# A change to a kernel

A Trainium2 kernel in raw Bass. Each change is traced through the code before it is run; then its result is given, and at the end why.

## The inputs

From the reference program:

~~~python
kernel_name = 'mk_lm_tower_d1_tok_ids768_r4_114790'
~~~

The reference program's inputs, by name, type and shape:

~~~text
x: int32 [4, 512]
L0_tok_tables: float32 [8, 4096, 24]
L0_tok_ln_scale: float32 [192]
L0_tok_ln_bias: float32 [192]
L0_attn_qkv_w: float32 [576, 192]
L0_attn_qkv_b: float32 [576]
L0_attn_proj_w: float32 [192, 192]
L0_attn_proj_b: float32 [192]
L0_ffn_gate_w: float32 [8, 192]
L0_ffn_w1: float32 [8, 192, 768]
L0_ffn_b1: float32 [8, 768]
L0_ffn_w2: float32 [8, 768, 192]
L0_ffn_b2: float32 [8, 192]
~~~

## The kernel

This version passes the check below. Parts that the changes do not touch are left out, as marked.

~~~python
from collections import Counter
from contextlib import ExitStack
import concourse.bass as bass
from concourse import mybir
F32 = mybir.dt.float32
BF16 = mybir.dt.bfloat16
I32 = mybir.dt.int32
U32 = mybir.dt.uint32
ALU = mybir.AluOpType
ACT = mybir.ActivationFunctionType
AX_X = mybir.AxisListType.X
P = 128
B, N, C = 4, 512, 192
NH, D = 12, 16
BUCKETS = 4096
CT = N // P
TILES = B * CT
KC, KW = 2, 96
GH = 4
GB = NH // GH
NG = B * GB
GC = GH * D
Q_PARTS, K_PARTS = "HMHMHL", "HHMMLH"
Q_ORDER, K_ORDER = (0, 2, 4, 1, 3, 5), (0, 1, 5, 2, 3, 4)
SD = len(Q_PARTS) * D
SLOTS = (4, 2)
UG = 2 * GH
VW = D + 1
E, HID = 8, 768
HC = HID // P
TOPK = 2
NBLK = (B * N * TOPK) // P + E - 1
DUMP = B * N
QSCALE = D ** -0.5
SIM_SCALE = 10.0
RING = 6
PRING = 12
XRING = 4
AHEAD = 8
LOOP_END = 32
W1W = HID + HID // 2
HB = HC // 2
OFF_C, OFF_E = 11, 54
PROJ = ("q_proj", "k_proj", "c_proj")
NORM = ("stats", "moments", "rstd")
IN_NORMS = [("embed_norm", x) for x in (*NORM, "centre", "affine")] + [("attn_stats", x) for x in NORM]
def schedule():
    ev = []
    def at(t, rank, kind, *args):
        ev.append((t, rank, kind, args))
    for b in range(B):
        a = GB * UG * b
        first, last = b == 0, b == B - 1
        for i, (norm, part) in enumerate(IN_NORMS):
            at({0: -9, 1: -3 + i / 10}.get(b, a - 40 + i * 1.25), 1, norm, b, part)
        at(-8 if first else a - 21, 0, "attn_norm", b)
        for j in range(2):
            h = j / 2
            at(-7 + h if first else a - 16.5 + h, 0, "x_transpose", b, j)
            at(-4 + h if first else a - 11 + j, 0, "v_proj", b, j)
        for i, kind in enumerate(PROJ):
            at(-6 + i if first else a - 15 + 1.25 * i, 0, kind, b)
            at(-5.7 + i if first else a - 14 + 1.25 * i, 1, "mid", kind, b)
        d = a + GB * UG - UG + OFF_C + UG + 4.25
        f = a + GB * UG - UG + OFF_E + UG + 5
        for j in range(2):
            h = j / 2
            at(d + h, 6, "o_transpose", b, 0, j)
            at(d + 1.5 + 2 * h, 6, "proj_norm", b, j)
            at(d + (3.5 if last else 8) + h, 6, "t_transpose", b, j)
            at(d + (4 if last else 8.75) + h, 6, "mid", "t_transpose", b, j)
            at(f + h, 6, "o_transpose", b, 1, j)
            at(f + 2.25 + h, 6, "proj_out", b, j)
            at(f + 9 + h, 6, "gate_transpose", b, j)
        at(d + 2.6 if last else d + 2.8, 6, "unit_tokens", b, "squares")
        at(f + 3, 6, "out_norm", b, "stats")
        at(f + 3.5, 6, "out_norm", b, "moments")
        at(d + 2.7 if last else d + 3.2, 6, "unit_tokens", b, "rstd")
        at(f + 4, 6, "out_norm", b, "rstd")
        at(d + 2.8 if last else d + 5, 6, "unit_tokens", b, "scale")
        at(f + 5.3, 6, "out_norm", b, "apply")
        at(f + 12, 6, "gate_logits", b)
    for g in range(NG):
        a = UG * g
        b = g // GB
        ready = GB * UG * b + GB * UG - UG + OFF_C + UG + 4.5 + (4.6 if b == B - 1 else 8.4)
        for r in range(len(Q_PARTS)):
            if g == 0:
                at(-4.7 if r < 3 else -3.2, 1, "load_qk", g, r)
            else:
                at(-3 + g if g < GB else a - (12.5 if g % GB else 8) + r / 2, 1, "load_qk", g, r)
            at(max(ready, a + OFF_E - 8) + r / 2, 7, "load_sim", g, r)
        for q in range(UG):
            for j in range(2):
                at(a + q + j / 2, 2, "max_unit", g, q, j)
                at(a + OFF_C + q + j / 2 - 0.25, 3, "exp_unit", g, q, j)
                at(a + OFF_E + q + j / 2, 4, "sim_unit", g, q, j)
            at(a + OFF_E + q + 1.25, 0, "mask", g, q)
        at(a + UG + 0.25, 5, "max_row", g)
        for c in range(CT):
            at(a + OFF_C + 4 + 2 * c, 5, "pv", g, c, 0)
            at(a + OFF_E + 4 + 2 * c, 5, "pv", g, c, 1)
        at(a + OFF_C + UG + 2, 1, "save", g, 0)
        at(a + OFF_E + UG + 2.75, 1, "save", g, 1)
        at(a + OFF_C + UG + 3.25, 5, "normalise", g, 0)
        at(a + OFF_E + UG + 4, 5, "normalise", g, 1)
    ev.sort(key=lambda e: (e[0], e[1]))
    return [(kind, args) for _, _, kind, args in ev]
PLACE = {
    ('embed_norm', 'stats'): (
        0, 10, 60, 179),
    ('embed_norm', 'moments'): (
        1, 16, 65, 207),
    ('embed_norm', 'rstd'): (
        2, 27, 72, 231),
    ('embed_norm', 'centre'): (
        3, 34, 82, 233),
    ('load_qk',): (
        4, 5, 6, 12, 15, 17, 19, 20, 21, 22, 23, 25, 28, 29, 30, 31, 32, 42, 104, 111, 112, 113, 120, 123, 124, 132,
        136, 137, 143, 158, 174, 181, 185, 186, 189, 194, 246, 251, 265, 271, 274, 280, 287, 292, 293, 297, 302, 304,
        342, 348, 351, 352, 356, 362, 429, 483, 491, 497, 505, 511, 522, 523, 527, 538, 546, 560, 616, 617, 623, 631,
        639, 640),
    ('embed_norm', 'affine'): (
        7, 37, 91, 245),
    ('attn_stats', 'stats'): (
        8, 38, 96, 260),
    ('attn_stats', 'moments'): (
        9, 41, 108, 266),
    ('attn_stats', 'rstd'): (
        11, 44, 148, 272),
    ('attn_norm',): (
        13, 45, 175, 344),
    ('x_transpose',): (
        14, 18, 53, 64, 205, 212, 377, 384),
    ('q_proj',): (
        24, 67, 218, 399),
    ('mid', 'q_proj'): (
        26, 74, 224, 418),
    ('k_proj',): (
        33, 71, 222, 412),
    ('c_proj',): (
        35, 80, 234, 416),
    ('mid', 'k_proj'): (
        36, 78, 226, 421),
    ('v_proj',): (
        39, 43, 84, 92, 242, 249, 504, 514),
    ('mid', 'c_proj'): (
        40, 89, 241, 434),
    ('max_unit',): (
        46, 47, 48, 49, 50, 51, 52, 54, 55, 56, 57, 58, 59, 61, 62, 63, 66, 68, 69, 73, 75, 76, 77, 79, 81, 86, 87,
        90, 94, 97, 99, 101, 105, 107, 110, 116, 119, 122, 127, 128, 131, 134, 139, 140, 145, 146, 150, 152, 155, 157,
        161, 162, 167, 168, 171, 173, 178, 180, 184, 188, 193, 197, 199, 201, 203, 208, 209, 210, 217, 220, 223, 227,
        230, 232, 239, 240, 247, 252, 254, 257, 259, 263, 269, 273, 278, 282, 286, 289, 291, 296, 299, 301, 308, 310,
        313, 318, 320, 322, 327, 331, 335, 338, 339, 346, 350, 354, 357, 358, 363, 367, 372, 376, 383, 387, 392, 395,
        402, 406, 409, 415, 422, 426, 432, 433, 442, 445, 451, 454, 462, 466, 471, 476, 482, 488, 495, 500, 509, 516,
        521, 528, 534, 537, 545, 550, 557, 563, 573, 577, 582, 586, 589, 594, 599, 601, 608, 612, 621, 626, 633, 637,
        645, 648, 655, 658, 663, 666, 672, 675, 678, 680, 693, 694, 707, 708, 714, 717, 725, 729, 737, 744, 749, 753,
        759, 764, 770, 773, 780, 784, 789, 791, 798, 804),
    ('max_row',): (
        70, 115, 164, 216, 268, 326, 393, 486, 572, 656, 736, 820),
    ('exp_unit',): (
        83, 85, 88, 93, 95, 98, 100, 103, 106, 109, 114, 118, 121, 125, 126, 130, 133, 135, 138, 144, 147, 149, 151,
        154, 156, 160, 163, 166, 169, 170, 172, 177, 182, 183, 187, 192, 195, 196, 200, 204, 206, 213, 214, 215, 219,
        221, 225, 229, 235, 237, 238, 244, 248, 253, 255, 258, 262, 267, 275, 276, 279, 284, 288, 290, 295, 300, 303,
        307, 309, 311, 315, 319, 321, 325, 330, 334, 337, 343, 345, 349, 353, 355, 359, 364, 366, 371, 375, 379, 390,
        398, 400, 401, 405, 411, 414, 423, 425, 431, 436, 441, 444, 450, 453, 461, 465, 470, 477, 481, 487, 494, 499,
        512, 515, 520, 526, 533, 542, 544, 549, 555, 562, 568, 576, 581, 585, 592, 593, 597, 600, 606, 611, 619, 625,
        632, 635, 644, 647, 653, 654, 662, 664, 671, 674, 679, 685, 690, 692, 700, 705, 713, 716, 723, 732, 735, 743,
        746, 752, 758, 761, 769, 772, 778, 781, 786, 794, 797, 803, 808, 812, 814, 817, 828, 831, 833, 837, 841, 845,
        850, 853, 858, 862, 867, 868, 873, 875, 880, 886, 887, 891, 893, 898, 901),
    ('pv', 0): (
        102, 117, 129, 141, 153, 165, 176, 190, 202, 211, 228, 236, 256, 270, 285, 305, 317, 332, 347, 361, 378, 396,
        417, 437, 455, 489, 503, 529, 551, 578, 595, 614, 641, 659, 676, 697, 720, 739, 760, 785, 790, 827, 838, 854,
        870, 884, 897, 911),
    ('save', 0): (
# ... lines 176 to 239 left out
def group(kind, args):
    if kind == "pv":
        return kind, args[2]
    if kind in ("save", "normalise", "o_transpose"):
        return kind, args[1]
    if kind == "mid":
        return kind, args[0]
    return (kind, *(a for a in args[1:] if isinstance(a, str)))
def order():
    ev = [None] * sum(len(places) for places in PLACE.values())
    seen = Counter()
    for kind, args in schedule():
        name = group(kind, args)
        ev[PLACE[name][seen[name]]] = (kind, args)
        seen[name] += 1
    return ev
EVENTS = order()
PSUM_KINDS = ("x_transpose", *PROJ, "v_proj", "max_unit", "max_row", "exp_unit", "normalise",
              "o_transpose", "proj_norm", "t_transpose", "sim_unit", "proj_out", "gate_transpose", "gate_logits")
UNIT = {ev: k for k, ev in enumerate(e for e in EVENTS if e[0] in PSUM_KINDS)}
SPLIT = {ev: k for k, ev in enumerate(e for e in EVENTS if e[0] in (*PROJ, "t_transpose"))}
def unit(kind, *args):
    return UNIT[(kind, args)]
def build(nc, ids, table, ln_scale, ln_bias, qkv_wt, qkv_b, proj_wt, proj_b, proj_wt_n, proj_b_n, gate_wt, w1, b1, w2, b2, out):
    ctx = ExitStack()
    with ctx:
        def sb(name, shape, dt=F32):
            return ctx.enter_context(nc.sbuf_tensor(name, shape, dt))
        def sem(name):
            return ctx.enter_context(nc.semaphore(name))
        x2_rows = nc.dram_tensor("x2_rows", (B * N, 2 * P), F32).ap()
        ident = sb("ident", [P, P])
        ids_sb = sb("ids_sb", [P, TILES], I32)
        rows_sb = sb("rows_sb", [P, TILES], I32)
        H = sb("H", [P, TILES, C])
        X = sb("X", [P, CT, C])
# ... lines 276 to 290 left out
        LG = sb("LG", [P, TILES, E])
# ... lines 292 to 294 left out
        def carve(arena, pos, free):
            v = arena[:, pos[0]:pos[0] + free]
            pos[0] += free
            return v
        P1 = carve(arena1, at1, PRING * N).rearrange("p (s n) -> p s n", s=PRING)
        XT = carve(arena1, at1, KC * N).rearrange("p (k n) -> p k n", k=KC)
        WQKV = carve(arena1, at1, KC * 3 * C).rearrange("p (k m) -> p k m", k=KC)
        PART = N // 2
        arena3 = sb("arena3", [P, 15 * PART + 2 * KC * N])
        PARTS = {nm: arena3[:, i * PART:(i + 1) * PART].bitcast(BF16)
                 for i, nm in enumerate(r + part for r in ("q", "k", "c", "t0", "t1") for part in "HML")}
        RESTS = 2 * KC
        REST = [arena3[:, 15 * PART + i * N:15 * PART + (i + 1) * N] for i in range(RESTS)]
        late_stacks = [sb(f"late_stacks{i}", [P, GH * N], BF16)[:, :] for i in range(SLOTS[0] + 1)]
        QS = [[carve(arena1, at1, GH * N // 2)[0:SD + 2].bitcast(BF16).rearrange("p (h n) -> p h n", h=GH) if i < 3
               else late_stacks[4][0:SD + 2].rearrange("p (h n) -> p h n", h=GH) for i in range(SLOTS[0])],
              [sb(f"QS1_{i}", [SD, GH, N], BF16)[:, :, :] for i in range(SLOTS[1])]]
        KS = [[late_stacks[i][0:SD + 2].rearrange("p (h n) -> p h n", h=GH) for i in range(SLOTS[0])],
# ... lines 313 to 318 left out
        V = [carve(arena2, at2, CT * NH * VW).rearrange("p (c h w) -> p c h w", c=CT, h=NH) for _ in range(B)]
        P2 = carve(arena2, at2, PRING * N).rearrange("p (s n) -> p s n", s=PRING)
        ACCS = carve(arena2, at2, 2 * N).rearrange("p (s n) -> p s n", s=2)
        O = [sb(f"O{ps}", [P, CT, C]) for ps in range(2)]
        OT = sb("OT", [P, KC, N])
        b1_sb = sb("b1_sb", [P, E, HC])
        xg_sb = sb("xg_sb", [P, XRING, 2 * P])
        T = sb("T", [P, CT, C])
        SQ = sb("SQ", [P, CT, C])
        PW = sb("PW", [KW + 1, KC, C])
        PWN = sb("PWN", [KW + 1, KC, C])
        GT = sb("GT", [KW, KC, E])
        MX = sb("MX", [P, 2, 4 * GH])
        MRH = sb("MRH", [4 * GH, 2, P], BF16)
        MRM = sb("MRM", [4 * GH, 2, P], BF16)
# ... lines 334 to 363 left out
        NQ = TOPK * TILES
        HQ = NQ // 2
# ... lines 366 to 383 left out
        HT = [v.rearrange("p (k t) -> p k t", k=HC) for v in (*(carve(arena3, at3, HID) for _ in range(2)),
# ... lines 385 to 387 left out
        XG = [xg_sb[:, i, :] for i in range(XRING)]
        XGT = [OT[:, :, i * P:(i + 1) * P] for i in range(2)]
        Y = [T[:, 2 + i, :] for i in range(2)]
        psum = ctx.enter_context(nc.psum_tensor("psum", [P, 8, N], F32))
        acc = [psum[:, 6, :], psum[:, 7, :]]
        def slot(k):
            return psum[:, k % RING, :]
        by_expert = psum[:, 6, 0:E * (TILES + 1)].rearrange("p (e t) -> p e t", e=E)
        def slot_tiles(k):
            return psum[:, k % RING, 0:2 * C].rearrange("p (c d) -> p c d", c=2)
        hid_ps = [[psum[:, 2 * i + hc // HB, hc % HB * P:(hc % HB + 1) * P] for hc in range(HC)] for i in range(2)]
        xgt_ps = [psum[:, 4 + i, 0:KC * P].rearrange("p (k t) -> p k t", k=KC) for i in range(2)]
        y_ps = [psum[:, 6 + i, 0:C] for i in range(2)]
        ids_in, lnw_in, wqkv_in, pw_in, gt_in = (sem(s) for s in ("ids_in", "lnw_in", "wqkv_in", "pw_in", "gt_in"))
        ident_set, consts_set, ones_set, stack_ones_set, rows_ready = (
            sem(x) for x in ("ident_set", "consts_set", "ones_set", "stack_ones_set", "rows_ready"))
        gathered = [sem(f"gathered0_{c}") for c in range(CT)] + [sem(f"gathered{b}") for b in range(1, B)]
        filled = [sem(f"psum_filled{s}") for s in range(RING)]
        freed = [sem(f"psum_freed{s}") for s in range(RING)]
        hi_written, mid_written, lo_written, row_hi = (sem(x) for x in ("hi_written", "mid_written", "lo_written", "row_hi"))
        x_ready = sem("x_ready")
# ... lines 409 to 434 left out
        def wait_filled(e, k):
            e.wait_ge(filled[k % RING], k // RING + 1)
        def wait_consumed(e, k):
            e.wait_ge(freed[k % RING], k // RING + 1)
        def split_of(kind, args):
            return f"t{args[1]}" if kind == "t_transpose" else kind[0]
        def split_source(role, g):
            kind = "t_transpose" if role == "T" else "c_proj" if g % GB == 2 else f"{role.lower()}_proj"
            return kind, ((g // GB, 1 if g % GB == 2 else 0) if role == "T" else (g // GB,))
        def part_rows(role, part, g):
            source = split_source(role, g)
            half = g % GB if g % GB < 2 else int(role != "Q")
            return PARTS[split_of(*source) + part][GC * half:GC * half + GC, :]
        LOADS = 16 * len(Q_PARTS)
        def lo_part(eng, kind, *args):
            n = SPLIT[(kind, args)]
            part = split_of(kind, args)
            eng.wait_ge(mid_written, n + 1)
            eng.tensor_tensor(PARTS[part + "L"], REST[n % RESTS], PARTS[part + "M"], ALU.subtract).then_inc(lo_written, 1)
        def load_part(eng, g, r, ps, dst, role, parts, done):
            n = SPLIT[split_source(role, g)]
            eng.wait_ge({"H": hi_written, "M": mid_written, "L": lo_written}[parts[r]], n + 1)
            last_reader = ("exp_unit", "sim_unit")[ps]
            if g >= SLOTS[ps]:
                wait_filled(eng, unit(last_reader, g - SLOTS[ps], UG - 1, 1))
            eng.dma_start(dst[g % SLOTS[ps]][r * D:(r + 1) * D, :, :].rearrange("d h n -> d (h n)"),
                          part_rows(role, parts[r], g)).then_inc(done[g % SLOTS[ps]], 16)
        def wait_past(e, s_, v):
            if not isinstance(v, int) or v > 0:
                e.wait_ge(s_, v)
        def over_pairs(eng, step):
            for j in range(0, XRING, 2):
                step(j, j)
            with eng.Fori(1, LOOP_END // XRING) as turn_no:
                for r in range(0, XRING, 2):
                    step(XRING * turn_no + r, r)
            for j in range(LOOP_END, NBLK, 2):
                step(j, j % XRING)
        def pair(j):
            return [j + h for h in range(2) if not isinstance(j, int) or j + h < NBLK]
        with nc.Block() as block:
            @block.sync
            def _(sp):
                sp.dma_start(ids_sb[:, :].rearrange("p (b c) -> p b c", b=B),
                             ids.rearrange("b (p c) -> p b c", c=CT)).then_inc(ids_in, 16)
                sp.dma_start(scale_b[:, :], ln_scale.partition_broadcast(P)).then_inc(lnw_in, 16)
                sp.dma_start(bias_b[:, :], ln_bias.partition_broadcast(P)).then_inc(lnw_in, 16)
                sp.dma_start(WQKV[0:KW], qkv_wt.rearrange("(k p) m -> p k m", k=KC)).then_inc(wqkv_in, 16)
                sp.dma_start(WQKV[KW:KW + 1, 0, :], qkv_b.unsqueeze(0)).then_inc(wqkv_in, 16)
                sp.dma_start(PW[0:KW], proj_wt.rearrange("(k p) m -> p k m", k=KC)).then_inc(pw_in, 16)
                sp.dma_start(PW[KW:KW + 1, 0, :], proj_b.unsqueeze(0)).then_inc(pw_in, 16)
                sp.dma_start(PWN[0:KW], proj_wt_n.rearrange("(k p) m -> p k m", k=KC)).then_inc(pw_in, 16)
                sp.dma_start(PWN[KW:KW + 1, 0, :], proj_b_n.unsqueeze(0)).then_inc(pw_in, 16)
                sp.dma_start(b1_sb[:, :, :], b1).then_inc(b1_in, 16)
                sp.dma_start(GT[:, :, :], gate_wt.rearrange("(k p) e -> p k e", k=KC)).then_inc(gt_in, 16)
                for kind, args in EVENTS:
                    if kind == "load_qk":
                        g, r = args
                        load_part(sp, g, Q_ORDER[r], 0, QS[0], "Q", Q_PARTS, qk_loaded["q"])
                    elif kind == "max_row":
                        g, = args
                        wait_consumed(sp, unit("max_row", g))
                        for r, m in enumerate((MRH, MRM)):
                            sp.dma_start(QS[0][g % SLOTS[0]][SD + r:SD + r + 1, :, :].rearrange("o h n -> o (h n)"),
                                         m[:, g % 2, :]).then_inc(row_loaded[g % SLOTS[0]], 16)
                    elif kind == "load_sim":
                        g, r = args
                        load_part(sp, g, Q_ORDER[r], 1, QS[1], "T", Q_PARTS, sim_loaded["q"])
                        if args == (NG - 1, len(Q_PARTS) - 1):
                            sp.wait_ge(pv_done[0], CT * NG)
                            for e in range(E):
                                sp.dma_start(w1_sb[:, e, 0:HID], w1[e, 0:P, :]).then_inc(w1_in, 16)
                            for h in range(2):
                                sp.dma_start(w1_sb[h * P // 2:(h + 1) * P // 2, :, HID:W1W],
                                             w1[:, P:C, h * HID // 2:(h + 1) * HID // 2].rearrange("e p h -> p e h")).then_inc(w1_in, 16)
                            sp.wait_ge(zeros_set, 1)
                            for i in range(2):
                                sp.dma_start(out[DUMP + i * P:DUMP + (i + 1) * P, :], zeros[:, :]).then_inc(dump_in, 16)
                    elif kind == "normalise" and args == (NG - 1, 1):
                        wait_filled(sp, unit("normalise", NG - 1, 1))
                        sp.wait_ge(pv_done[0], CT * NG)
                        for e in range(E):
                            sp.dma_start(w2_sb[:, e], w2[e].rearrange("(k p) d -> p k d", p=P)).then_inc(w2_in, 16)
                    elif kind == "out_norm" and args[1] == "apply":
                        b = args[0]
                        sp.wait_ge(x2_ready, b + 1)
                        rows, tiles = x2_rows.rearrange("(p t) d -> p t d", t=TILES), slice(CT * b, CT * (b + 1))
                        sp.dma_start(rows[:, tiles, 0:C], X2[:, :, :]).then_inc(x2_stored, 16)
                        sp.dma_start(rows[:, tiles, C:2 * P], X2[:, :, P:C]).then_inc(x2_stored, 16)
                        sp.dma_start(out[0:B * N, :].rearrange("(p t) d -> p t d", t=TILES)[:, tiles, :],
                                     H[:, tiles, :]).then_inc(h_stored, 16)
                sp.wait_ge(lists_ready, 1)
                sp.dma_start(b2_b, b2.partition_broadcast(P)).then_inc(b2_in, 16)
                for i in range(2):
                    sp.wait_ge(scattered[i], 16 * ((NBLK + 1 - i) // 2))
            @block.gpsimd
            def _(pool):
                pool.memset(ident[:, :], 0.0).then_inc(pool_step, 1)
                pool.wait_ge(pool_step, 1)
                pool.affine_select(out=ident[:, :], in_=ident[:, :], compare_op=ALU.not_equal, fill=1.0, base=0,
                                   pattern=[[-1, P]], channel_multiplier=1).then_inc(ident_set, 1)
                pool.wait_ge(rows_ready, 1)
                def look_up(b):
                    for t in range(CT * b, CT * (b + 1)):
                        pool.indirect_dma_start(H[:, t, :], None, table,
                                                bass.IndirectOffsetOnAxis(ap=rows_sb[:, t:t + 1], axis=0)
                                                ).then_inc(gathered[t] if b == 0 else gathered[CT + b - 1], 16)
# ... lines 542 to 578 left out
                def gather(j):
                    if j >= XRING:
                        pool.wait_ge(xgt_filled, j - XRING + 1)
                    pool.indirect_dma_start(XG[j % XRING], None, x2_rows,
                                            bass.IndirectOffsetOnAxis(ap=slot_token[:, j:j + 1], axis=0)
                                            ).then_inc(xg_loaded[j % XRING], 16)
# ... lines 585 to 600 left out
            def _(act):
                logs = [0]
                def inverse_root(dst, log, src, eps):
                    act.activation(log, src, ACT.Ln, bias=eps).then_inc(log_done, 1)
                    logs[0] += 1
                    act.wait_ge(log_done, logs[0])
                    return act.activation(dst, log, ACT.Exp, scale=-0.5)
                act.preload_act_table_set("natural_log_exp_and_others")
                act.wait_ge(eps_set, 1)
                for kind, args in EVENTS:
# ... lines 611 to 638 left out
                    k = unit(kind, *args)
                    done = freed[k % RING]
                    s = slot(k)
                    if kind == "x_transpose":
                        b, j = args
# ... lines 644 to 702 left out
                def step(j0, r0):
                    for h, j in enumerate(pair(j0)):
                        e = act.value_load(blk_expert[0:1, bass.ds(j, 1)], min_val=0, max_val=E - 1)
                        act.wait_ge(hid_filled, j + 1)
                        wait_past(act, y_filled, j - XRING + 1)
                        for hc in range(HC):
                            last = act.activation(HT[r0 + h][:, hc, :], hid_ps[h][hc], ACT.Gelu,
                                                  bias=b1_sb[:, bass.ds(e, 1), hc:hc + 1].rearrange("p o h -> p (o h)"))
                        last.then_inc(hid_done, 1)
# ... lines 712 to 715 left out
            def _(dve):
                steps = [0]
                def link(ins):
                    steps[0] += 1
                    ins.then_inc(dve_step, 1)
                    dve.wait_ge(dve_step, steps[0])
                chain_at = {}
                def chain(name, ins):
                    steps[0] += 1
                    chain_at[name] = steps[0]
                    ins.then_inc(dve_step, 1)
                def norm_part(name, part, mean_var, src, done, fetched=None):
                    if part == "stats":
                        for c in range(CT):
                            if fetched is not None:
                                dve.wait_ge(fetched[c], 16)
                            last = dve.bn_stats(stats[name][:, c, :], src[:, c, :])
                        chain(name, last)
                    elif part == "moments":
                        dve.wait_ge(dve_step, chain_at[name])
                        for c in range(CT):
                            last = dve.bn_aggr(mean_var[:, c, :], stats[name][:, c, :])
                        last.then_inc(done, 1)
                def refine(root, term, x, add):
                    link(dve.scalar_tensor_tensor(term, root, -0.5, root, ALU.mult, ALU.mult))
                    link(dve.scalar_tensor_tensor(term, x, add, term, ALU.add, ALU.mult))
                    link(dve.scalar_tensor_tensor(root, term, 1.5, root, ALU.add, ALU.mult))
                def norm_apply(dst, src, mean_var, rstd):
                    for c in range(src.shape[1]):
                        last = dve.tensor_scalar(dst[:, c, :], src[:, c, :], mean_var[:, c, 0:1], rstd[:, c:c + 1],
                                                 ALU.subtract, ALU.mult)
                    return last
# ... lines 748 to 753 left out
                for kind, args in EVENTS:
# ... lines 755 to 803 left out
                    elif kind in (*PROJ, "t_transpose"):
                        n = SPLIT[(kind, args)]
                        dve.wait_ge(hi_written, n + 1)
                        if n >= RESTS:
                            dve.wait_ge(lo_written, n - RESTS + 1)
                        dve.tensor_tensor(REST[n % RESTS], slot(k), PARTS[split_of(kind, args) + "H"], ALU.subtract).then_inc(freed[k % RING], 1)
                    elif kind == "max_unit":
                        g, q, j = args
# ... lines 812 to 814 left out
                        wait_filled(dve, k)
                        dve.tensor_reduce(MX[:, g % 2, CT * i + c:CT * i + c + 1], slot(k), AX_X, ALU.max
                                          ).then_inc(freed[k % RING], 1)
                    elif kind == "max_row":
                        g, = args
                        dve.wait_ge(row_hi, g + 1)
                        dve.scalar_tensor_tensor(MRM[:, g % 2, :], slot(k)[0:4 * GH, 0:P], -1.0,
                                                 MRH[:, g % 2, :], ALU.mult, ALU.subtract
                                                 ).then_inc(freed[k % RING], 1)
                    elif kind == "mask":
                        g, q = args
# ... lines 826 to 830 left out
                    elif kind == "normalise":
                        g, ps = args
                        wait_filled(dve, k)
                        v = slot(k).rearrange("p (c h w) -> p c h w", c=CT, h=GH)
                        link(dve.reciprocal(rec[:, :, :], v[:, :, :, D]))
                        if g % GB == 0:
# ... lines 837 to 839 left out
                        dve.tensor_tensor(o, v[:, :, :, 0:D], rec[:, :, :].unsqueeze(3).to_broadcast([P, CT, GH, D]),
                                          ALU.mult).then_inc(freed[k % RING], 1)
                    elif kind == "unit_tokens":
                        b, part = args
# ... lines 844 to 856 left out
                    elif kind == "proj_out":
                        b, j = args
                        h = H[:, CT * b + 2 * j:CT * b + 2 * j + 2, :]
                        wait_filled(dve, k)
                        dve.tensor_tensor(h, slot_tiles(k), h, ALU.add).then_inc(freed[k % RING], 1)
                    elif kind == "out_norm":
                        b, part = args
# ... lines 864 to 876 left out
                    elif kind == "gate_logits":
                        b, = args
                        wait_filled(dve, k)
                        dve.tensor_copy(LG[:, CT * b:CT * (b + 1), :],
                                        slot(k)[:, 0:CT * E].rearrange("p (c e) -> p c e", e=E)).then_inc(freed[k % RING], 1)
                def per_expert(v):
                    return v.unsqueeze(2).to_broadcast([P, TILES, E])
                a, bb, rest = (rt[nm][:, :, :] for nm in ("a", "b", "rest"))
                m, p0, p1, total = (col[nm][:, :] for nm in ("m", "p0", "p1", "s"))
                oh = [top_oh[:, n, :, :] for n in range(TOPK)]
                dve.wait_ge(acc_saved[0], NG)
                dve.memset(by_expert[:, :, 0], 0.0).then_inc(prefix_zeroed, 1)
                dve.wait_ge(iotas_set, 1)
                wait_consumed(dve, unit("gate_logits", B - 1))
                link(dve.tensor_reduce(m, LG[:, :, :], AX_X, ALU.max))
                dve.tensor_tensor(a, LG[:, :, :], per_expert(m), ALU.subtract).then_inc(shifted, 1)
                dve.wait_ge(exped, 1)
                link(dve.scalar_tensor_tensor(a, bb, 1.0, expert_rank[:, :, :], ALU.is_ge, ALU.mult))
                link(dve.tensor_reduce(m, a, AX_X, ALU.min))
                link(dve.tensor_tensor(oh[0], a, per_expert(m), ALU.is_equal))
                link(dve.scalar_tensor_tensor(rest, oh[0], -4.0, bb, ALU.mult, ALU.add))
                link(dve.tensor_reduce(p1, rest, AX_X, ALU.max))
                link(dve.tensor_tensor(a, rest, per_expert(p1), ALU.is_equal))
                link(dve.tensor_tensor(a, a, expert_rank[:, :, :], ALU.mult))
                link(dve.tensor_reduce(m, a, AX_X, ALU.min))
                link(dve.tensor_tensor(oh[1], a, per_expert(m), ALU.is_equal))
                dve.tensor_tensor(chose[:, :, :].rearrange("p e t -> p t e"), oh[0], oh[1], ALU.add).then_inc(chosen, 1)
                link(dve.tensor_reduce(total, bb, AX_X, ALU.add))
                link(dve.reciprocal(p0, total))
                link(dve.tensor_tensor(p1, p1, p0, ALU.mult))
                dve.wait_ge(counted, 1)
                by_tile = prefix[:, :, 0:TILES]
                link(dve.tensor_tensor_scan(prefix[:, :, :].rearrange("p e t -> p (e t)"), not_first[:, :, :].rearrange("p e t -> p (e t)"),
                                            psum[:, 6, 0:E * (TILES + 1)], 0.0, ALU.mult, ALU.add))
                cnt, end, base = (exp8[nm][:, :] for nm in ("n", "end", "base"))
                link(dve.tensor_scalar(exp8_i[:, :], prefix[:, :, TILES], float(P - 1), None, ALU.add))
                link(dve.tensor_scalar(exp8_i[:, :], exp8_i[:, :], P.bit_length() - 1, None, ALU.arith_shift_right))
                link(dve.tensor_copy(cnt, exp8_i[:, :]))
                link(dve.tensor_tensor_scan(end, ones[:, 0:E], cnt, 0.0, ALU.mult, ALU.add))
                link(dve.tensor_tensor(base, end, cnt, ALU.subtract))
                link(dve.scalar_tensor_tensor(by_tile, base.unsqueeze(2).to_broadcast([P, E, TILES]), float(P), by_tile, ALU.mult, ALU.add))
                link(dve.tensor_tensor(a, psum[:, 0, 0:P].rearrange("p (e t) -> p t e", e=E), by_tile.rearrange("p e t -> p t e"), ALU.add))
                link(dve.tensor_tensor(placed[:, :, :, :], top_oh[:, :, :, :], a.unsqueeze(1).to_broadcast([P, TOPK, TILES, E]), ALU.mult))
                link(dve.tensor_reduce(place[:, :, :], placed[:, :, :, :], AX_X, ALU.add))
                link(dve.tensor_copy(place_i[:, :, :], place[:, :, :]))
                link(dve.tensor_scalar(part_i[:, :, :], place_i[:, :, :], P.bit_length() - 1, None, ALU.arith_shift_right))
                link(dve.tensor_copy(blk_b[:, :, :], part_i[:, :, :]))
                blk = blk_b[:, :, :].rearrange("p n t -> p (n t)")
                dve.tensor_tensor(oh_blk, block_no_b[:, :].unsqueeze(1).to_broadcast([P, NQ, NBLK]),
                                  blk.unsqueeze(2).to_broadcast([P, NQ, NBLK]), ALU.is_equal).then_inc(blocks_marked, 1)
                dve.wait_ge(blocks_marked, 1)
                for n in range(TOPK):
                    dve.tensor_tensor(tag[:, n * TILES:(n + 1) * TILES, 1, :], oh_blk[:, n * TILES:(n + 1) * TILES, :],
                                      tile_no[:, :].unsqueeze(2).to_broadcast([P, TILES, NBLK]), ALU.mult).then_inc(tags_ready, 1)
                link(dve.tensor_scalar(part_i[:, :, :], place_i[:, :, :], P - 1, None, ALU.bitwise_and))
                link(dve.tensor_copy(row_f[:, :, :], part_i[:, :, :]))
                rows = row_f[:, :, :].rearrange("p n t -> p (n t)")
                for q in range(NQ):
                    dve.tensor_scalar(oh_row[q // HQ][:, q % HQ, :], slot_no[:, :], rows[:, q:q + 1], None, ALU.is_equal).then_inc(row_ready, 1)
                dve.wait_ge(listed, 1)
                tok = slot_tmp
                link(dve.tensor_copy(slot_weight[:, :], psum[:, 2, NBLK:2 * NBLK]))
                link(dve.tensor_tensor(tok, psum[:, 2, 0:NBLK], slot_weight[:, :], ALU.add))
                dve.tensor_scalar(slot_token[:, :], tok, -1.0, 0.0, ALU.add, ALU.max).then_inc(tokens_ready, 1)
                for i in range(2):
                    odd = slice(i, NBLK, 2)
                    last = dve.tensor_scalar(slot_dump[:, odd], tok[:, odd], 0.0, dump_1[:, i:i + 1], ALU.is_equal, ALU.mult)
                link(last)
                dve.scalar_tensor_tensor(slot_dest[:, :], tok, -1.0, slot_dump, ALU.add, ALU.add)
                link(dve.tensor_tensor(blk_ge, block_no[0:1, :].unsqueeze(2).to_broadcast([1, NBLK, E]),
                                       end[0:1, :].unsqueeze(1).to_broadcast([1, NBLK, E]), ALU.is_ge))
                link(dve.tensor_reduce(blk_expert_f[:, :], blk_ge, AX_X, ALU.add))
                link(dve.tensor_tensor(changes, blk_expert_f[:, 1:NBLK], blk_expert_f[:, 0:NBLK - 1], ALU.not_equal))
                dve.scalar_tensor_tensor(scatter_after[:, 1:NBLK], changes, 16.0,
                                         landed_two[:, :, :].rearrange("o a b -> o (a b)")[:, 0:NBLK - 1], ALU.mult, ALU.add)
                dve.tensor_scalar(blk_expert[:, :], blk_expert_f[:, :], float(E - 1), None, ALU.min).then_inc(lists_ready, 1)
                dve.wait_ge(lists_ready, 1)
                def split_weights():
                    link(dve.scalar_tensor_tensor(m, p0, 1e-9, p1, ALU.add, ALU.add))
                    link(dve.reciprocal(m, m))
                    dve.tensor_tensor(weight[:, 0, :], p0, m, ALU.mult)
                    link(dve.tensor_tensor(weight[:, 1, :], p1, m, ALU.mult))
                    w = weight[:, :, :].rearrange("p n t -> p (n t)")
                    link(dve.tensor_copy(weight_part[0][:, :], w))
                    link(dve.tensor_tensor(weight_rest[:, :], w, weight_part[0][:, :], ALU.subtract))
                    link(dve.tensor_copy(weight_part[1][:, :], weight_rest[:, :]))
                    link(dve.tensor_tensor(weight_part[2][:, :], weight_rest[:, :], weight_part[1][:, :], ALU.subtract))
                def weigh_slots(h):
                    for i in range(3):
                        dve.tensor_tensor(wtag[h][:, :, i, :], oh_blk[:, h * HQ:(h + 1) * HQ, :],
                                          weight_part[i][:, h * HQ:(h + 1) * HQ].unsqueeze(2).to_broadcast([P, HQ, NBLK]),
                                          ALU.mult).then_inc(wtags_ready, 1)
                def gather_weights():
                    dve.wait_ge(weights_listed, 1)
                    parts = psum[:, 7, 0:3 * NBLK]
                    link(dve.tensor_copy(slot_weight[:, :], parts[:, 2 * NBLK:3 * NBLK]))
                    link(dve.tensor_tensor(slot_weight[:, :], parts[:, NBLK:2 * NBLK], slot_weight[:, :], ALU.add))
                    dve.tensor_tensor(slot_weight[:, :], parts[:, 0:NBLK], slot_weight[:, :], ALU.add).then_inc(weights_ready, 1)
                    dve.wait_ge(weights_ready, 1)
                def stage(j, i):
                    e = dve.value_load(blk_expert[0:1, bass.ds(j, 1)], min_val=0, max_val=E - 1)
                    wait_past(dve, hid_filled, j - 1)
                    dve.tensor_copy(W1S[i], w1_sb[:, bass.ds(e, 1), :].rearrange("p o h -> p (o h)")).then_inc(w1_staged, 1)
                def take_tokens(j, i):
                    dve.wait_ge(xgt_filled, j + 1)
                    dve.tensor_copy(XGT[i], xgt_ps[i]).then_inc(xgt_ready, 1)
                def weigh_output(j0, j, i):
                    e = dve.value_load(blk_expert[0:1, bass.ds(j, 1)], min_val=0, max_val=E - 1)
                    dve.wait_ge(y_filled, j + 1)
                    wait_past(dve, scattered[i], 8 * j0)
                    dve.tensor_tensor(Y[i], y_ps[i], b2_b[:, bass.ds(e, 1), :].rearrange("p o d -> p (o d)"), ALU.add).then_inc(y_biased, 1)
                    dve.wait_ge(y_biased, j + 1)
                    if not isinstance(j, int) or j >= 3:
                        landed = dve.value_load(scatter_after[0:1, bass.ds(j, 1)], min_val=16, max_val=16 * NBLK)
                        dve.wait_ge(scattered[1 - i], landed)
                    elif j >= 1:
                        dve.wait_ge(scattered[1 - i], 16 * ((j + 1) // 2))
                    dve.tensor_scalar(Y[i], Y[i], slot_weight[:, bass.ds(j, 1)], None, ALU.mult).then_inc(y_weighted, 1)
                def step(j0, r0):
                    later = pair(j0 + 4)
                    for i, j in enumerate(later):
                        stage(j, i)
                    for i, j in enumerate(later):
                        take_tokens(j, i)
                    if isinstance(j0, int) and j0 == 0:
                        gather_weights()
                    for i, j in enumerate(pair(j0)):
                        weigh_output(j0, j, i)
                dve.wait_ge(w1_in, 16 * (E + 2))
                stage(0, 0)
                take_tokens(0, 0)
                stage(1, 1)
                split_weights()
                take_tokens(1, 1)
                stage(2, 0)
                weigh_slots(0)
                stage(3, 1)
                take_tokens(2, 0)
                take_tokens(3, 1)
                weigh_slots(1)
                dve.wait_ge(b2_in, 16)
                over_pairs(dve, step)
            @block.tensor
            def _(pe):
                pe.wait_ge(ident_set, 1)
                for kind, args in EVENTS:
                    if kind == "pv":
                        if args == (0, 0, 0):
                            pe.wait_ge(ones_set, 1)
                        g, c, ps = args
                        b = g // GB
                        if ps == 0:
                            for q in (2 * c, 2 * c + 1):
                                for j in range(2):
                                    wait_consumed(pe, unit("exp_unit", g, q, j))
                            wait_consumed(pe, unit("v_proj", b, c // 2))
                        else:
                            pe.wait_ge(masked, UG * g + 2 * (c + 1))
                        if c == 0 and g >= 1:
                            pe.wait_ge(acc_saved[ps], g)
                        for i in range(GH):
                            n = 2 * UG * g + GH * c + i
                            last = pe.matmul(acc[ps][32 * i:32 * i + VW, :], V[b][:, c, GH * (g % GB) + i, :],
                                             (P1, P2)[ps][:, n % PRING, :], start=c == 0, stop=c == CT - 1)
                        last.then_inc(pv_done[ps], 1)
                        continue
                    if kind not in PSUM_KINDS:
                        continue
                    k = unit(kind, *args)
                    s = slot(k)
                    if k >= RING:
                        wait_consumed(pe, k - RING)
                    if kind in ("x_transpose", "t_transpose", "o_transpose", "gate_transpose"):
                        b, kc = args[0], args[-1]
                        src = O[args[1]] if kind == "o_transpose" else {"x_transpose": X, "t_transpose": T, "gate_transpose": X2}[kind]
                        if kind == "x_transpose":
                            pe.wait_ge(x_ready, b + 1)
                        elif kind == "gate_transpose":
                            pe.wait_ge(x2_ready, b + 1)
                        elif kind == "t_transpose":
                            pe.wait_ge(t_ready, b + 1)
                        else:
                            for g in range(GB * b, GB * b + GB):
                                wait_consumed(pe, unit("normalise", g, args[1]))
                        width, stride = (2 * GC, GC) if kind == "t_transpose" else (KW, KW)
                        for c in range(CT):
                            last = pe.transpose(s[0:width, c * P:(c + 1) * P], src[:, c, kc * stride:kc * stride + width],
                                                ident[:, :])
                    elif kind in PROJ:
                        b, = args
                        m0 = 2 * GC * PROJ.index(kind)
                        for kc in range(KC):
                            wait_consumed(pe, unit("x_transpose", b, kc))
                        if b == 0:
                            pe.wait_ge(wqkv_in, 32)
                            pe.wait_ge(consts_set, 1)
                        for kc in range(KC):
                            rows = KW + (kc == 0)
                            last = pe.matmul(s, WQKV[0:rows, kc, m0:m0 + 2 * GC], XT[0:rows, kc, :], start=kc == 0, stop=kc == KC - 1)
                    elif kind == "v_proj":
                        b, j = args
                        for kc in range(KC):
                            wait_consumed(pe, unit("x_transpose", b, kc))
                        for c in range(2):
                            for kc in range(KC):
                                rows = KW + (kc == 0)
                                last = pe.matmul(slot_tiles(k)[:, c, :], XT[0:rows, kc, (2 * j + c) * P:(2 * j + c + 1) * P],
                                                 WQKV[0:rows, kc, 2 * C:3 * C], start=kc == 0, stop=kc == KC - 1)
                    elif kind == "max_unit":
                        g, q, j = args
                        i, c, sl = (2 * q + j) % GH, q // 2, g % SLOTS[0]
                        if (q, j) == (0, 0):
                            for side in "qk":
                                pe.wait_ge(qk_loaded[side][sl], LOADS * (g // SLOTS[0] + 1))
                        last = pe.matmul(s, QS[0][sl][0:SD, i, c * P:(c + 1) * P], KS[0][sl][0:SD, i, :], start=True, stop=True)
                    elif kind == "exp_unit":
                        g, q, j = args
                        i, c, sl = (2 * q + j) % GH, q // 2, g % SLOTS[0]
                        if (g, q, j) == (0, 0, 0):
                            pe.wait_ge(stack_ones_set, SLOTS[0])
                        if (q, j) == (0, 0):
                            pe.wait_ge(row_loaded[sl], 32 * (g // SLOTS[0] + 1))
                        last = pe.matmul(s, KS[0][sl][:, i, c * P:(c + 1) * P], QS[0][sl][:, i, :], start=True, stop=True)
                    elif kind == "sim_unit":
                        g, q, j = args
                        i, c, sl = (2 * q + j) % GH, q // 2, g % SLOTS[1]
                        if (q, j) == (0, 0):
                            for side in "qk":
                                pe.wait_ge(sim_loaded[side][sl], LOADS * (g // SLOTS[1] + 1))
                        last = pe.matmul(s, QS[1][sl][:, i, c * P:(c + 1) * P], KS[1][sl][:, i, :], start=True, stop=True)
                    elif kind == "max_row":
                        g, = args
                        for q in range(UG - 2, UG):
                            for j in range(2):
                                wait_consumed(pe, unit("max_unit", g, q, j))
                        last = pe.transpose(s[0:4 * GH, 0:P], MX[:, g % 2, :], ident[:, :])
                    elif kind == "normalise":
                        g, ps = args
                        pe.wait_ge(acc_saved[ps], g + 1)
                        for c in range(CT):
                            last = pe.transpose(s[:, c * P:(c + 1) * P], ACCS[:, ps, c * P:(c + 1) * P], ident[:, :])
                    elif kind in ("proj_norm", "proj_out"):
                        b, j = args
                        norm = kind == "proj_norm"
                        for kc in range(KC):
                            wait_consumed(pe, unit("o_transpose", b, int(not norm), kc))
                        if b == 0:
                            pe.wait_ge(pw_in, 64)
                        for c in range(2):
                            for kc in range(KC):
                                rows = KW + (kc == 0)
                                last = pe.matmul(slot_tiles(k)[:, c, :], OT[0:rows, kc, (2 * j + c) * P:(2 * j + c + 1) * P],
                                                 (PWN if norm else PW)[0:rows, kc, :], start=kc == 0, stop=kc == KC - 1)
                    elif kind == "gate_logits":
                        b, = args
                        for kc in range(KC):
                            wait_consumed(pe, unit("gate_transpose", b, kc))
                        if b == 0:
                            pe.wait_ge(gt_in, 16)
                        for c in range(CT):
                            for kc in range(KC):
                                last = pe.matmul(s[:, c * E:(c + 1) * E], OT[0:KW, kc, c * P:(c + 1) * P], GT[:, kc, :],
                                                 start=kc == 0, stop=kc == KC - 1)
                    last.then_inc(filled[k % RING], 1)
                pe.wait_ge(iotas_set, 1)
                pe.wait_ge(prefix_zeroed, 1)
                pe.wait_ge(chosen, 1)
                pe.matmul(by_expert[:, :, 1:TILES + 1], ones_b[:, :], chose[:, :, :], start=True, stop=True)
                pe.matmul(psum[:, 0, 0:P].rearrange("p (e t) -> p e t", e=E), before_b[:, :], chose[:, :, :], start=True, stop=True).then_inc(counted, 1)
                pe.wait_ge(tags_ready, 3)
                for q in range(NQ):
                    pe.wait_ge(row_ready, q + 1)
                    last = pe.matmul(psum[:, 2, 0:2 * NBLK], oh_row[q // HQ][:, q % HQ, :], tag[:, q, :, :].rearrange("p s j -> p (s j)"),
                                     start=q == 0, stop=q == NQ - 1)
                last.then_inc(listed, 1)
                def turn(j, r):
                    i = r % 2
                    pe.wait_ge(xg_loaded[r], 16 // XRING * (j + XRING - r))
                    wait_past(pe, xgt_ready, j - 1)
                    pe.transpose(xgt_ps[i][:, 0, :], XG[r][:, 0:P], ident[:, :])
                    pe.transpose(xgt_ps[i][:, 1, :], XG[r][:, P:2 * P], ident[:, :]).then_inc(xgt_filled, 1)
                def first_wide(j, i):
                    pe.wait_ge(xgt_ready, j + 1)
                    pe.wait_ge(w1_staged, j + 1)
                    wait_past(pe, hid_done, j - 1)
                    for hc in range(HC):
                        pe.matmul(hid_ps[i][hc], W1S[i][:, hc * P:(hc + 1) * P], XGT[i][:, 0, :],
                                  start=hc % HB == 0, stop=False, skip_group_check=True)
                def first_narrow(j, i):
                    for m in range(HB):
                        for h in range(2):
                            half = slice(h * P // 2, (h + 1) * P // 2)
                            last = pe.matmul(hid_ps[i][HB * h + m], W1S[i][half, HID + m * P:HID + (m + 1) * P],
                                             XGT[i][half, 1, :], start=False, stop=True, skip_group_check=True)
                    last.then_inc(hid_filled, 1)
                def second_layer(j, i, r):
                    e = pe.value_load(blk_expert[0:1, bass.ds(j, 1)], min_val=0, max_val=E - 1)
                    pe.wait_ge(hid_done, j + 1)
                    wait_past(pe, y_weighted, j - 1)
                    if isinstance(j, int) and j == 1:
                        pe.wait_ge(weights_ready, 1)
                    for hc in range(HC):
                        last = pe.matmul(y_ps[i], HT[r][:, hc, :], w2_sb[:, bass.ds(e, 1), hc, :].rearrange("p o d -> p (o d)"),
                                         start=hc == 0, stop=hc == HC - 1)
                    last.then_inc(y_filled, 1)
                def list_weights():
                    for q in range(NQ):
                        if q % HQ == 0:
                            pe.wait_ge(wtags_ready, 3 * (q // HQ + 1))
                        last = pe.matmul(psum[:, 7, 0:3 * NBLK], oh_row[q // HQ][:, q % HQ, :],
                                         wtag[q // HQ][:, q % HQ, :, :].rearrange("p s j -> p (s j)"), start=q == 0, stop=q == NQ - 1)
                    last.then_inc(weights_listed, 1)
                def step(j0, r0):
                    later = pair(j0 + 2)
                    for i, j in enumerate(later):
                        first_wide(j, i)
                    for i, j in enumerate(later):
                        first_narrow(j, i)
                    if isinstance(j0, int) and j0 == 0:
                        list_weights()
                    for h, j in enumerate(pair(j0 + 4)):
                        turn(j, r0 + h)
                    for h, j in enumerate(pair(j0)):
                        second_layer(j, h, r0 + h)
                pe.wait_ge(lists_ready, 1)
                turn(0, 0)
                first_wide(0, 0)
                first_narrow(0, 0)
                turn(1, 1)
                first_wide(1, 1)
                first_narrow(1, 1)
                turn(2, 2)
                turn(3, 3)
                pe.wait_ge(w2_in, 16 * E)
                over_pairs(pe, step)
def kernel(x, L0_tok_tables, L0_tok_ln_scale, L0_tok_ln_bias, L0_attn_qkv_w, L0_attn_qkv_b, L0_attn_proj_w,
           L0_attn_proj_b, L0_ffn_gate_w, L0_ffn_w1, L0_ffn_b1, L0_ffn_w2, L0_ffn_b2):
    import numpy as np
    import concourse.bacc as bacc
    from concourse.bass_utils import run_bass_kernel_spmd
    primes = (31, 43, 59, 61, 73, 97, 103, 113)
    r = np.arange(BUCKETS)
    tables = np.asarray(L0_tok_tables)
    table = np.concatenate([tables[h][(r + 1) * p % BUCKETS] for h, p in enumerate(primes)], axis=1)
    by_width = np.arange(C).reshape(GB, GH, D).transpose(0, 2, 1).reshape(-1)
    whole, rest = by_width[:2 * GC], by_width[2 * GC:]
    qkv_cols = np.concatenate([whole, C + whole, rest, C + rest, 2 * C + np.arange(C)])
# ... lines 1224 to 1233 left out
    args = [nc.dram_tensor(k, a.shape, mybir.dt.from_np(a.dtype), kind="ExternalInput").ap() for k, a in arrays.items()]
    result = nc.dram_tensor("result", (B * N + 2 * P, C), F32, kind="ExternalOutput").ap()
# ... lines 1236 to 1239 left out
~~~

## The check

Each version is built for the chip and then run in the instruction-level simulator with its race detector on. The run must end, and the outputs must be finite and agree with the reference within bounds. A version can fail by a data race, a semaphore race, a deadlock, NaN or inf, wrong values, a read of memory that it has not written, or a refusal by the build. The simulator fills memory that was never written with NaN and refuses most reads of bytes that still belong to an earlier tile.

## Change 1, to the kernel above

~~~diff
--- before.py
+++ after.py
@@ -37,6 +37,8 @@
 PRING = 12
 XRING = 4
 AHEAD = 8
+HEAD_TURNS = 135
+LOAD_TURNS = 45
 LOOP_END = 32
 W1W = HID + HID // 2
 HB = HC // 2
@@ -1018,7 +1020,11 @@
                 over_pairs(dve, step)
             @block.tensor
             def _(pe):
+                def keep_clock(bank, n):
+                    for _ in range(n):
+                        pe.transpose(bank[:, 0:P], ident[:, :], ident[:, :])
                 pe.wait_ge(ident_set, 1)
+                keep_clock(slot(0), HEAD_TURNS)
                 for kind, args in EVENTS:
                     if kind == "pv":
                         if args == (0, 0, 0):
@@ -1085,6 +1091,8 @@
                     elif kind == "max_unit":
                         g, q, j = args
                         i, c, sl = (2 * q + j) % GH, q // 2, g % SLOTS[0]
+                        if (g, q, j) == (0, 0, 0):
+                            keep_clock(s, LOAD_TURNS)
                         if (q, j) == (0, 0):
                             for side in "qk":
                                 pe.wait_ge(qk_loaded[side][sl], LOADS * (g // SLOTS[0] + 1))
~~~

### Trace

1. Hunks in order.
 - Hunk 1 adds the integers `HEAD_TURNS = 135` and `LOAD_TURNS = 45`. It touches no memory.
 - Hunk 2 adds `keep_clock(bank, n)`, which issues n copies of `pe.transpose(bank[:, 0:P], ident[:, :], ident[:, :])`, and calls it on `slot(0)` (bank 0, columns 0..127) after `pe.wait_ge(ident_set, 1)`. No semaphore is incremented.
 - Hunk 3 calls `keep_clock(s, LOAD_TURNS)` once, at `max_unit` (0,0,0), before the `qk_loaded` waits.

2. Names and operands. `slot(k)` is `psum[:, k % RING, :]`, so `slot(0)[:, 0:P]` is [128,128] F32, 512 bytes of a 2 KiB bank. `ident` is [P, P] F32, so the input and output dtypes match. TensorE reads SBUF and writes PSUM, which is legal. The existing `max_row` transpose has the same form, with F32 input and `ident`. The constants are module-level and `slot` is an enclosing function.

3. Is `ident` written before the first read? Pool does `pool.memset(ident...)` with `pool_step`, waits on it, then runs `affine_select(...).then_inc(ident_set, 1)`. The increment sits on the last writer, and PE's `pe.wait_ge(ident_set, 1)` stands ahead of the first `keep_clock`. No printed line writes `ident` later. The 180 new reads are all ordered after the write.

4. Can another engine touch bank 0 during the 135 turns? The PSUM units at the start, from PLACE, are `x_transpose` at 14 and 18, `q_proj` 24, `k_proj` 33, `c_proj` 35, `v_proj` 39 and 43, then `max_unit` 46. These are k = 0..6, then 7. The first user of bank 0 is k=0, `x_transpose` (0,0). Its consumer goes by `filled[0]`, which reaches 1 only from `last.then_inc(filled[k % RING], 1)` on PE, after the head turns in program order. The consumer body is partly left out, but `filled[0]` and what follows it cannot move before PE's increment. The printed PSUM writes by DVE (`by_expert` memset) are in bank 6 and come after `acc_saved[0]` reaches NG. No collision appears.

5. Does PE itself overwrite safely at k=0? `if k >= RING` skips the wait at k=0, so four transposes write `s[0:96, c*P:(c+1)*P]` right after turn 135. The Trainium skill's TensorE page says matmuls start and complete in program order, so the last writer of columns 0..127, rows 0..95 is the real c=0 transpose. Rows 96..127 keep identity values, but bank 0's next unit is k=6 (`v_proj`), whose `slot_tiles` matmuls write 128 partitions × 384 columns with `start` true on kc=0. The residue does not enter a sum.

6. Hunk 3's bank: k=7 gives bank 7 % 6 = 1. Before the branch, `wait_consumed(pe, k - RING)` is for k=1: `freed[1] >= 1`, the release of `x_transpose` (0,1). The turns come after that wait, so they write only a bank already handed back. Which read raises that release is left out; the real `max_unit` matmul needs the same release before it writes the whole bank, and the turns touch a subset of that bank behind the same wait.

7. Could the turns disturb neighbours' open accumulations? `v_proj` k=5 and k=6 are in banks 5 and 0, `k_proj` and `c_proj` in banks 3 and 4; `pv` uses banks 6 and 7. A transpose clears bits only in its own bank, here bank 1, where no group is open. Nothing is lost.

8. Does stale identity survive into the maxima? After the turns PE waits for `qk_loaded`, then issues a matmul with `start=True, stop=True` into all of `s`, [128,512], the same 128 partitions. It overwrites columns 0..127. Only then does `filled[1]` rise to 2, and DVE's `tensor_reduce` waits `wait_filled(dve, 7)`, which is `filled[1] >= 2`. `filled[1]` is not touched by the turns, so its count still matches. Different row tiles? Both start at partition 0 (128 rows against 96), as the projections already mix 97 and 96 rows in one bank.

9. Deadlock: the turns wait on nothing and signal nothing. The loads behind `qk_loaded` depend on `hi_written`, `mid_written` and `lo_written`, fed by units already issued on PE before k=7. Delaying PE by 45 short transposes removes no producer. The condition fires once, so a middle trip (g=5) and the last (g=11) are unchanged.

10. Weighing: no fault is found. The riskiest new access is the 45 writes into bank 1; `wait_consumed(pe, k - RING)` before them and the `start=True` full-bank matmul after them close it. The left-out consumer lines are the only residue of doubt. The forecast is that the version passes.

Verdict before the run: it passes the check (chance of passing: 95 in 100).

### Result

The version passed the check. It also gave the right result on a Trainium2 chip.

## Why change 1 passed

A near version failed with a data race:

~~~text
PsumBankConflict: PSUM bank conflict (core 0): Activation READ(psum) and the earlier PE WRITE(psum) both use PSUM bank 5, partitions 0-31, and nothing orders them: the earlier instruction is PE instruction #168 and engine Activation is only synchronized with PE instructions through #153.
Prior Instruction I-6252 :  PE Matmult out=[dt.float32@psum_set+2560:[[4096, 128], [1, 128]]] in=[dt.float32@ident_set:[[128, 128], [1, 128]], dt.float32@ident_set:[[128, 128], [1, 128]]] start_tensor_calc=True stop_tensor_calc=True is_transpose=True tile_size=(128, 128) tile_position=(0, 0) 
[cut]
~~~

From that version to this one:

~~~diff
--- before.py
+++ after.py
@@ -1021,9 +1021,9 @@
             @block.tensor
             def _(pe):
-                def keep_clock(n):
+                def keep_clock(bank, n):
                     for _ in range(n):
-                        pe.transpose(psum[:, RING - 1, 0:P], ident[:, :], ident[:, :])
+                        pe.transpose(bank[:, 0:P], ident[:, :], ident[:, :])
                 pe.wait_ge(ident_set, 1)
-                keep_clock(HEAD_TURNS)
+                keep_clock(slot(0), HEAD_TURNS)
                 for kind, args in EVENTS:
                     if kind == "pv":
@@ -1093,5 +1093,5 @@
                         i, c, sl = (2 * q + j) % GH, q // 2, g % SLOTS[0]
                         if (g, q, j) == (0, 0, 0):
-                            keep_clock(LOAD_TURNS)
+                            keep_clock(s, LOAD_TURNS)
                         if (q, j) == (0, 0):
                             for side in "qk":
~~~

The place most easily broken is the second call, `keep_clock(s, LOAD_TURNS)`, because other engines are by then reading the ring. At `max_unit` (0,0,0) k is 7, so `s` is bank 1. Ahead of it in program order, `wait_consumed(pe, k - RING)` waits for `freed[1] >= 1`, the release of `x_transpose` (0,1). The turns therefore write only a bank already handed back. The real matmul with `start=True` then overwrites them before `filled[1]` reaches 2.

The near version wrote `psum[:, RING - 1, 0:P]`, bank 5, at the same point. Bank 5 then held k=5, `v_proj` (0,0), and its release is awaited by PE only at k=11. The message's offset 2560 is 5 × 512, bank 5. Counting PE matmuls and transposes from one, 135 head turns, 8 transposes, 6 projection and 4 `v_proj` matmuls make 153, which fits "through #153". Four more for `v_proj` (0,1) make 157, so #168 fits the eleventh load turn. The Activation read is likely the consumer of `v_proj` (0,0); the message does not name it.

The deciding rule is the code's ring handshake. The skill page on PSUM adds that two engines must not use one bank and quadrant at once; the message applies it.

The head call runs before any `filled` increment, so bank 0 has no reader.

The trace in hindsight. The forecast was right. Step 6 decided it: bank 1 and `freed[1] >= 1` for k=1, followed by step 8's overwrite and `filled[1] >= 2`. Recounted against the code, k=0..7, the banks 5, 0, 3, 4 and 1, 384 columns, and g=11 as the last group all agree. The 180 in step 3 counts turns, each of which reads `ident` twice. Step 4 leaned partly on a left-out consumer body, step 3 on no unprinted write to `ident`, and step 6 on the unseen read that raises `freed[1]`. The pass under the race detector settles these for the simulator; the right chip result agrees. The trace did not consider a fixed bank, so the near version's fault is what step 6's wait excludes.

To carry over. When filler matmuls or transposes are added to PE among units that share a PSUM ring, work out which bank they write at that point and check that PE has already waited for the release of that bank's last unit. A wait for another slot's release that was made before that one, as `freed[1] >= 1` was here, does not cover it.
